# A change to a kernel

A Trainium2 kernel in raw Bass. Each change is traced through the code before it is run; then its result is given, and at the end why.

## The kernel

This version passes the check below.

~~~python
import concourse.bass as bass
from concourse import mybir
from contextlib import ExitStack
F32 = mybir.dt.float32
U32 = mybir.dt.uint32
ALU = mybir.AluOpType
ACT = mybir.ActivationFunctionType
AX_X = mybir.AxisListType.X
P = 128
BANK = 512
QUAD = 32
U_TILES = 3
W_SLOTS = 3
SLOTS = 8
T_LAG = 3
S_LAG = 3
V_LAG = 1
H_LAG = 3
GROUP_LAG = 3
TURN_FROM, TURN_BACK = 11, 6
LATE_UNITS = 14
SHARES = [(0, 1.0, 0.0, 0.0, 0.0), (14, 0.6, 0.28, 0.12, 0.0), (140, 0.52, 0.28, 0.0, 0.2)]
def cut_units(N, E, BB):
    owed = {by: 0.0 for by in "TSVH"}
    units, stretches = [], []
    def add(**d):
        at = [x for x in SHARES if x[0] <= len(units)][-1][1:]
        for by, share in zip("TSVH", at):
            owed[by] += share
        if d["by"] != "C":
            owed[d["by"]] -= 1
        else:
            owed["T"] -= 1
        units.append(dict(d, q=len(stretches) - 1))
    for s in range(2):
        for n in range(N // 2):
            stretches.append({"s": s, "n": n, "first": len(units), "w": 0 if n % 2 == 0 else 3 * E})
            if n % 2:
                add(s=s, n=n, by="C")
            many = n - n % 2
            for m in range(0, many, 4):
                if many - m < 4:
                    add(s=s, n=n, by="T", m=m)
                    continue
                at = [x for x in SHARES if x[0] <= len(units)][-1][1:]
                last = n == N // 2 - 1 and m + 8 > many - 4
                if last or owed["T"] + at[0] >= 1 or at[0] == 1:
                    add(s=s, n=n, by="T", m=m)
                    add(s=s, n=n, by="T", m=m + 2)
                else:
                    for c in range(2):
                        at = [x for x in SHARES if x[0] <= len(units)][-1][1:]
                        by = max([by for by, share in zip("SVH", at[1:]) if share > 0], key=lambda by: owed[by])
                        add(s=s, n=n, by=by, m=m, c=2 * s + c)
            stretches[-1]["end"] = len(units)
    for s in range(2):
        turned = [d for d in units if d["s"] == s and d["by"] in "TC"]
        groups = -(-(len(turned) + E // 8) // (QUAD // 2))
        for x, d in enumerate(turned):
            at = groups * (QUAD // 2) - len(turned) + x
            d["g"], d["r"] = divmod(at, QUAD // 2)
        flat = {}
        for d in units:
            if d["s"] == s and d["by"] not in "TC":
                d["z"] = flat.setdefault((d["n"], d["m"]), 16 * len(flat))
    return units, stretches
def group_counts(units, s):
    turned = 1 + max(d["g"] for d in units if d["s"] == s and d["by"] in "TC")
    flat = max([16 + d["z"] for d in units if d["s"] == s and d["by"] not in "TC"] + [0])
    return turned, flat
def cluster_pairs(n):
    a = 2 * n - 2
    return [((a, a + 1), (a + 1, a + 2)), ((a + 2, a), (a + 3, a)), ((a + 2, a + 3), (a + 3, a + 1))]
def tower_rows(N, E, BB, DC):
    units = cut_units(N, E, BB)[0]
    rows = []
    for s in range(2):
        turned, flat = group_counts(units, s)
        at = [None] * (P * (turned + -(-flat // P)))
        for d in units:
            if d["s"] != s:
                continue
            if d["by"] in "TC":
                tiles = cluster_pairs(d["n"]) if d["by"] == "C" else [
                    tuple((2 * (d["m"] + x) + y, 2 * d["n"] + h) for y in range(2)) for h in range(2) for x in range(2)]
                for t, halves in enumerate(tiles):
                    for y, pair in enumerate(halves):
                        at[d["g"] * P + t * QUAD + 2 * d["r"] + y] = tuple(sorted(pair))
            else:
                for h in range(2):
                    for x in range(8):
                        at[turned * P + d["z"] + 8 * h + x] = (2 * d["m"] + x, 2 * d["n"] + h)
        for x in range(DC):
            assert at[x] is None
            at[x] = x
        rows.append(at)
    return rows
def pairwise_tower_kernel(nc, dense_ctx, ids, tables, param, W_top1, b_top1, W_top2, b_top2, W_top3, out):
    B, N = ids.shape
    E = tables[0].shape[1]
    BB = B // P
    HALVES = 2
    PER = BB // HALVES
    PB = PER * P
    NC = N // 2
    DC = dense_ctx.shape[0] // 2
    H1, H2 = W_top2.shape
    M1, M2 = H1 // P, H2 // P
    ROOMS = 2
    assert 2 * E == P and BB == 4 and 2 * PB == BANK and N % 4 == 0 and DC == QUAD // 2 and M1 == 4 and M2 == 2
    units, stretches = cut_units(N, E, BB)
    NU, NQ = len(units), len(stretches)
    counts = [group_counts(units, s) for s in range(HALVES)]
    G = [t + -(-f // P) for t, f in counts]
    ZF = max(f for t, f in counts)
    def is_turned(u):
        return units[u]["by"] in "TC"
    def done_by(kinds, u):
        return sum(1 for x in units[:u + 1] if x["by"] in kinds)
    def rows_of(s, g):
        return P if g < counts[s][0] else min(P, counts[s][1] - (g - counts[s][0]) * P)
    def members(s, g):
        t = counts[s][0]
        return [u for u in range(NU) if units[u]["s"] == s and
                (units[u]["g"] == g if is_turned(u) else g >= t and units[u]["z"] // P == g - t)]
    def tiles_of(u):
        return range(3 if units[u]["by"] == "C" else 4)
    sum_at = {}
    after = 0
    turned_units = [u for u in range(NU) if is_turned(u)]
    for x, u in enumerate(turned_units):
        d = units[u]
        new = x > 0 and (d["s"], d["g"]) != (units[turned_units[x - 1]]["s"], units[turned_units[x - 1]]["g"])
        after = max(after, u + T_LAG + (GROUP_LAG if new else 0))
        if x + 1 < len(turned_units) and d["s"] == 0:
            after = min(after, NU - 1)
        sum_at.setdefault(after, []).append(u)
    summed_at = {u: at for at, us in sum_at.items() for u in us}
    def group_end(s, g):
        if g < counts[s][0]:
            return max(summed_at[u] for u in members(s, g))
        return max(u + {"S": S_LAG + 4, "V": V_LAG, "H": H_LAG}[units[u]["by"]] for u in members(s, g))
    early = [g for g in range(G[1]) if group_end(1, g) <= NU - LATE_UNITS]
    late = sorted([g for g in range(G[1]) if g not in early], key=lambda g: group_end(1, g))
    assert late[-1] == counts[1][0] - 1
    bank_at = {}
    taken = set()
    def place(u, what, step=1):
        while u in taken:
            u += 1
        taken.add(u)
        bank_at.setdefault(min(u, NU), []).append(what)
        return u + step
    for q in range(1, NQ):
        n = stretches[q]["n"]
        at = stretches[q]["first"]
        if q >= TURN_FROM:
            at = max(at - TURN_BACK, 0)
        if n == 0 and stretches[q]["s"] == 1:
            at = stretches[q + 1]["first"] - TURN_BACK - 2
        if q < TURN_FROM:
            bank_at.setdefault(at, []).append(("x", stretches[q]["s"], n))
            taken.add(at)
        else:
            place(at, ("x", stretches[q]["s"], n))
    after = 0
    for g in sorted(range(counts[0][0], G[0]), key=lambda g: group_end(0, g)):
        after = place(max(after, group_end(0, g) + 1), ("group", 0, g))
    after = max(after, max(group_end(0, g) for g in range(G[0])) + 2)
    for m in range(M1):
        after = place(after, ("layer1", 0, m), 3)
    reload_after = after
    for m in range(M2):
        after = place(after, ("layer2", 0, m), 3)
    after = place(after, ("layer3", 0, 0))
    assert reload_after < min(group_end(1, g) for g in range(G[1]) if g >= ROOMS)
    def room(s, g):
        return g if s == 0 else (G[0] + g) % (max(G) + ROOMS)
    after = 0
    for g in sorted([g for g in early if g >= counts[1][0]], key=lambda g: group_end(1, g)):
        after = place(max(after, group_end(1, g) + 1), ("group", 1, g))
    after = max([after] + [group_end(1, g) + 2 for g in early])
    for m in range(M1):
        after = place(after, ("part", 1, m), 2)
    assert after < NU
    bank_order = [("x", 0, 0)] + [e for u in range(NU + 1) for e in bank_at.get(u, [])]
    bank_count = {e: x + 1 for x, e in enumerate(bank_order)}
    emptied_at = {}
    for s in range(HALVES):
        for g in range(counts[s][0]):
            emptied_at.setdefault(group_end(s, g), []).append((s, g))
    zbank_order = [e for u in range(2 * NU) for e in emptied_at.get(u, [])]
    zbank_count = {e: x + 1 for x, e in enumerate(zbank_order)}
    reduce_at = {}
    for u in range(NU):
        if units[u]["by"] in "VH":
            reduce_at.setdefault(min(u + (V_LAG if units[u]["by"] == "V" else H_LAG), NU - 1), []).append(u)
    with ExitStack() as ctx:
        def sb(name, shape, dt=F32):
            return ctx.enter_context(nc.sbuf_tensor(name, shape, dt))
        def ps(name, shape):
            return ctx.enter_context(nc.psum_tensor(name, shape, F32))
        def sem(name):
            return ctx.enter_context(nc.semaphore(name))
        WIDE = max(x["w"] + (x["n"] - x["n"] % 2) * P for x in stretches)
        rows_id = sb("rows_id", [P, BB, N], ids.dtype)
        emb = sb("emb", [P, BB, N, E])
        xT = sb("xT", [P, HALVES, NC, PB])
        w = sb("w", [P, W_SLOTS, WIDE])
        prod = sb("prod", [P, SLOTS, 2 * BANK])
        z = sb("z", [P, BB, ZF])
        zT = sb("zT", [P, max(G) + ROOMS, PB])
        w1 = sb("w1", [P, max(G), H1])
        w2 = sb("w2", [P, M1, H2])
        w3 = sb("w3", [P, M2])
        b1 = sb("b1", [P, M1])
        b2 = sb("b2", [P, M2])
        dense = sb("dense", [QUAD, B])
        h1 = sb("h1", [P, M1, PB])
        h2 = sb("h2", [P, M2, PB])
        yT = sb("yT", [1, B])
        ident = sb("ident", [P, P])
        sel = sb("sel", [P, 2 * QUAD - 2])
        upsum = [ps(f"upsum{t}", [P, 2, BANK]) for t in range(U_TILES)]
        abank = ps("abank", [P, BANK])
        zbank = ps("zbank", [P, BANK])
        ids_in = sem("ids_in")
        weights_in = sem("weights_in")
        w1_in = sem("w1_in")
        gathered = [[sem(f"gathered{s}_{n}") for n in range(NC)] for s in range(HALVES)]
        w_in = [sem(f"w_in{t}") for t in range(W_SLOTS)]
        ident_zero = sem("ident_zero")
        ident_ready = sem("ident_ready")
        sel_zero = sem("sel_zero")
        sel_ready = sem("sel_ready")
        u_ready = sem("u_ready")
        multiplied = sem("multiplied")
        halved = sem("halved")
        reduced_v = sem("reduced_v")
        reduced_s = sem("reduced_s")
        summed = sem("summed")
        zbank_free = sem("zbank_free")
        abank_full = sem("abank_full")
        abank_free = sem("abank_free")
        l1_done = sem("l1_done")
        h1_ready = sem("h1_ready")
        l2_done = sem("l2_done")
        h2_ready = sem("h2_ready")
        y_done = sem("y_done")
        y_ready = sem("y_ready")
        stored = sem("stored")
        WEIGHTS = 16 * 5
        def slot(u):
            return prod[:, u % SLOTS, :]
        def z_view(u):
            d = units[u]
            return z[:, d["c"], d["z"]:d["z"] + 16]
        block = ctx.enter_context(nc.Block())
        @block.sync
        def _(sp):
            sp.dma_start(rows_id[:], ids.rearrange("(c p) f -> p c f", p=P)).then_inc(ids_in, 16)
            loads = [q for q in range(NQ) if stretches[q]["end"] > stretches[q]["first"]]
            at_param = {}
            at = 0
            for n in range(NC):
                at_param[n] = at
                at += (0 if n % 2 == 0 else 3 * E) + (n - n % 2) * P
            def load(x):
                d = stretches[loads[x]]
                cols = d["w"] + (d["n"] - d["n"] % 2) * P
                if x >= W_SLOTS:
                    sp.wait_ge(u_ready, stretches[loads[x - W_SLOTS]]["end"])
                sp.dma_start(w[:, x % W_SLOTS, 0:cols], param[:, at_param[d["n"]]:at_param[d["n"]] + cols]).then_inc(w_in[x % W_SLOTS], 16)
            for x in range(W_SLOTS):
                load(x)
            sp.dma_start(dense[:], dense_ctx).then_inc(weights_in, 16)
            sp.dma_start(b1[:], b_top1).then_inc(weights_in, 16)
            sp.dma_start(b2[:], b_top2).then_inc(weights_in, 16)
            sp.dma_start(w3[:], W_top3).then_inc(weights_in, 16)
            sp.dma_start(w2[:], W_top2.rearrange("(m p) n -> p m n", p=P)).then_inc(weights_in, 16)
            sp.dma_start(w1[:, 0:G[0], :], W_top1[0][:, 0:G[0], :]).then_inc(w1_in, 16)
            reloaded = False
            for x in range(W_SLOTS, len(loads)):
                if not reloaded and stretches[loads[x - W_SLOTS]]["end"] > reload_after:
                    sp.wait_ge(abank_full, bank_count[("layer1", 0, M1 - 1)])
                    sp.dma_start(w1[:, 0:G[1], :], W_top1[1][:, 0:G[1], :]).then_inc(w1_in, 16)
                    reloaded = True
                load(x)
            assert reloaded
            sp.wait_ge(y_ready, 1)
            sp.dma_start(out.rearrange("b o -> o b"), yT[:]).then_inc(stored, 16)
            sp.wait_ge(stored, 16)
        @block.gpsimd
        def _(pool):
            pool.memset(ident[:], 0.0).then_inc(ident_zero, 1)
            pool.wait_ge(ident_zero, 1)
            pool.affine_select(out=ident[:], in_=ident[:], compare_op=ALU.not_equal, fill=1.0, base=0,
                               pattern=[[-1, P]], channel_multiplier=1).then_inc(ident_ready, 1)
            pool.wait_ge(ids_in, 16)
            for s in range(HALVES):
                for n in range(NC):
                    for f in (2 * n, 2 * n + 1):
                        for c in range(s * PER, (s + 1) * PER):
                            pool.indirect_dma_start(
                                emb[:, c, f, :], None, tables[f],
                                bass.IndirectOffsetOnAxis(ap=rows_id[:, c, f:f + 1].bitcast(U32), axis=0),
                            ).then_inc(gathered[s][n], 16)
            for u in range(NU):
                if units[u]["by"] == "H":
                    pool.wait_ge(multiplied, u + 1)
                    p = slot(u).rearrange("p (q h f) -> p q h f", h=2, f=E // 2)
                    pool.tensor_tensor(p[:, :, 0, :], p[:, :, 0, :], p[:, :, 1, :], ALU.add).then_inc(halved, 1)
        @block.tensor
        def _(pe):
            pe.wait_ge(ident_ready, 1)
            events = [0]
            opened = {}
            def take_abank():
                if events[0]:
                    pe.wait_ge(abank_free, events[0])
                events[0] += 1
            def turn_x(s, n):
                pe.wait_ge(gathered[s][n], 16 * 2 * PER)
                take_abank()
                for c in range(PER):
                    last = pe.transpose(abank[:, c * P:(c + 1) * P],
                                        emb[:, s * PER + c, 2 * n:2 * n + 2, :].rearrange("p i e -> p (i e)"), ident[:])
                last.then_inc(abank_full, 1)
            def turn_group(s, g):
                us = members(s, g)
                for kinds, done in (("VH", reduced_v), ("S", reduced_s)):
                    mine = [u for u in us if units[u]["by"] in kinds]
                    if mine:
                        pe.wait_ge(done, done_by(kinds, mine[-1]))
                take_abank()
                at = (g - counts[s][0]) * P
                for c in range(PER):
                    last = pe.transpose(abank[0:rows_of(s, g), c * P:(c + 1) * P],
                                        z[:, s * PER + c, at:at + rows_of(s, g)], ident[:])
                last.then_inc(abank_full, 1)
            def layer1(to, s, m, groups, start, stop):
                for g in groups:
                    last = pe.matmul(to, w1[0:rows_of(s, g), g, m * P:(m + 1) * P], zT[0:rows_of(s, g), room(s, g), :],
                                     start=start and g == groups[0], stop=stop and g == groups[-1])
                return last
            def fill_abank(what, s, m):
                if what == "x":
                    turn_x(s, m)
                    return
                if what == "group":
                    turn_group(s, m)
                    return
                take_abank()
                to = abank[:, 0:PB]
                if what in ("layer1", "part") and m == 0:
                    pe.wait_ge(weights_in, WEIGHTS)
                    pe.wait_ge(w1_in, 16 * (s + 1))
                    groups = early if what == "part" else list(range(G[s]))
                    pe.wait_ge(zbank_free, max(zbank_count[(s, g)] for g in groups if g < counts[s][0]))
                if what == "layer1":
                    last = layer1(to, s, m, list(range(G[s])), True, True)
                if what == "part":
                    last = layer1(to, s, m, early, True, True)
                if what == "layer2":
                    for x in range(M1):
                        last = pe.matmul(to, w2[:, x, m * P:(m + 1) * P], h1[:, x, :], start=(x == 0), stop=(x == M1 - 1))
                if what == "layer3":
                    for x in range(M2):
                        last = pe.matmul(abank[0:1, 0:PB], w3[:, x:x + 1], h2[:, x, :], start=(x == 0), stop=(x == M2 - 1))
                last.then_inc(abank_full, 1)
            def sum_unit(u):
                d = units[u]
                s, g = d["s"], d["g"]
                pe.wait_ge(multiplied, u + 1)
                mine = [x for x in members(s, g)]
                first = {t: [x for x in mine if t in tiles_of(x)][0] for t in range(4)}
                final = {t: [x for x in mine if t in tiles_of(x)][-1] for t in range(4)}
                if u == mine[0]:
                    if zbank_count[(s, g)] > 1:
                        pe.wait_ge(zbank_free, zbank_count[(s, g)] - 1)
                    else:
                        pe.wait_ge(sel_ready, 1)
                    if g == 0:
                        pe.wait_ge(weights_in, WEIGHTS)
                        pe.matmul(zbank[0:QUAD, 0:PB], ident[0:QUAD, 0:QUAD], dense[:, s * PB:(s + 1) * PB], start=True, stop=False)
                for t in tiles_of(u):
                    last = pe.matmul(zbank[t * QUAD:(t + 1) * QUAD, 0:PB], sel[:, QUAD - 2 - 2 * d["r"]:2 * QUAD - 2 - 2 * d["r"]],
                                     slot(u)[:, t * PB:(t + 1) * PB], start=(u == first[t] and not (g == 0 and t == 0)),
                                     stop=(u == final[t]))
                last.then_inc(summed, 1)
            def cluster(u):
                d = units[u]
                s, n = d["s"], d["n"]
                t = upsum[u % U_TILES]
                lo, hi = slice(0, E), slice(E, 2 * E)
                ws = w[:, x_load % W_SLOTS, :]
                pe.matmul(t[:, 0, PB:2 * PB], ws[lo, E:3 * E], xT[lo, s, n - 1, :], start=True, stop=True)
                pe.matmul(t[0:E, 1, 0:PB], ws[hi, E:2 * E], xT[hi, s, n, :], start=True, stop=True)
                pe.matmul(t[E:2 * E, 0, 0:PB], ws[lo, 0:E], xT[lo, s, n, :], start=True, stop=True)
                pe.matmul(t[E:2 * E, 1, 0:PB], ws[hi, 2 * E:3 * E], xT[hi, s, n - 1, :], start=True, stop=True)
                return pe.matmul(t[0:E, 0, 0:PB], ws[hi, 0:E], xT[hi, s, n - 1, :], start=True, stop=True)
            x_load = -1
            turn_x(0, 0)
            for u in range(NU):
                d = units[u]
                for what, s, m in bank_at.get(u, []):
                    fill_abank(what, s, m)
                s, n = d["s"], d["n"]
                if u == stretches[d["q"]]["first"]:
                    x_load += 1
                    pe.wait_ge(abank_free, bank_count[("x", s, n)])
                    pe.wait_ge(w_in[x_load % W_SLOTS], 16 * (x_load // W_SLOTS + 1))
                if u >= U_TILES:
                    pe.wait_ge(multiplied, u - U_TILES + 1)
                if d["by"] == "C":
                    last = cluster(u)
                else:
                    base = stretches[d["q"]]["w"] + d["m"] * P
                    many = 2 if d["by"] == "T" else 1
                    for x in range(many):
                        for h in range(2):
                            rows = slice(h * E, (h + 1) * E)
                            if d["by"] == "T":
                                last = pe.matmul(upsum[u % U_TILES][:, h, x * PB:(x + 1) * PB],
                                                 w[rows, x_load % W_SLOTS, base + x * P:base + (x + 1) * P], xT[rows, s, n, :],
                                                 start=True, stop=True)
                            else:
                                at = (d["c"] - s * PER) * P
                                last = pe.matmul(upsum[u % U_TILES][:, h, :], xT[rows, s, n, at:at + P],
                                                 w[rows, x_load % W_SLOTS, base:base + BANK], start=True, stop=True)
                last.then_inc(u_ready, 1)
                for x in sum_at.get(u, []):
                    sum_unit(x)
            s = HALVES - 1
            homes = [(abank[:, 0:PB], None)] + [(upsum[x % U_TILES][:, h, 0:PB], x) for x, h in ((NU - 3, 0), (NU - 3, 1), (NU - 2, 0))]
            pe.wait_ge(abank_free, events[0])
            def lay_out(m):
                to, x = homes[m]
                if x is not None:
                    pe.wait_ge(multiplied, x + 1)
                pe.matmul(to, ident[:], h1[:, m, :], start=True, stop=False)
            flat_late = [g for g in late if g >= counts[s][0]]
            for g in flat_late:
                turn_group(s, g)
            if flat_late:
                pe.wait_ge(abank_free, events[0])
            rest = [x for at in sorted(sum_at) if at >= NU for x in sum_at[at]]
            for x in rest[:-1]:
                sum_unit(x)
            for m in range(M1):
                lay_out(m)
            sum_unit(rest[-1])
            pe.wait_ge(zbank_free, len(zbank_order))
            for m in range(M1):
                layer1(homes[m][0], s, m, late, False, True).then_inc(l1_done, 1)
            last_tile = upsum[(NU - 1) % U_TILES]
            for m in range(M1):
                pe.wait_ge(h1_ready, m + 1)
                for x in range(M2):
                    last = pe.matmul(last_tile[:, x, 0:PB], w2[:, m, x * P:(x + 1) * P], h1[:, m, :],
                                     start=(m == 0), stop=(m == M1 - 1))
                    if m == M1 - 1:
                        last.then_inc(l2_done, 1)
            for x in range(M2):
                pe.wait_ge(h2_ready, x + 1)
                last = pe.matmul(zbank[0:1, 0:PB], w3[:, x:x + 1], h2[:, x, :], start=(x == 0), stop=(x == M2 - 1))
            last.then_inc(y_done, 1)
        @block.vector
        def _(dve):
            dve.memset(sel[:], 0.0).then_inc(sel_zero, 1)
            dve.wait_ge(sel_zero, 1)
            dve.memset(sel[0:E, QUAD - 2:QUAD - 1], 1.0)
            dve.memset(sel[E:2 * E, QUAD - 1:QUAD], 1.0).then_inc(sel_ready, 1)
            def reduce(u):
                if units[u]["by"] == "H":
                    dve.wait_ge(halved, done_by("H", u))
                    v = slot(u).rearrange("p (q h f) -> p q h f", h=2, f=E // 2)[:, :, 0, :]
                else:
                    dve.wait_ge(multiplied, u + 1)
                    v = slot(u).rearrange("p (q f) -> p q f", f=E)
                dve.tensor_reduce(z_view(u), v, AX_X, ALU.add).then_inc(reduced_v, 1)
            for u in range(NU):
                d = units[u]
                s, n = d["s"], d["n"]
                if u >= SLOTS:
                    x = u - SLOTS
                    by = units[x]["by"]
                    if by in "TC":
                        dve.wait_ge(summed, done_by("TC", x))
                    elif by == "S":
                        dve.wait_ge(reduced_s, done_by("S", x))
                    else:
                        dve.wait_ge(reduced_v, done_by("VH", x))
                dve.wait_ge(u_ready, u + 1)
                t = upsum[u % U_TILES]
                to = slot(u)
                if d["by"] == "C":
                    dve.tensor_tensor(to[:, 0:2 * PB], t[:, 0, :], xT[:, s, n - 1:n + 1, :].rearrange("p m b -> p (m b)"), ALU.mult)
                    dve.tensor_tensor(to[:, 2 * PB:3 * PB], t[:, 1, 0:PB], xT[:, s, n, :], ALU.mult).then_inc(multiplied, 1)
                else:
                    if d["by"] == "T":
                        f = xT[:, s:s + 1, d["m"]:d["m"] + 2, :].rearrange("p s m b -> p s (m b)")
                    else:
                        f = emb[:, d["c"]:d["c"] + 1, 2 * d["m"]:2 * d["m"] + 8, :].rearrange("p c j f -> p c (j f)")
                    dve.tensor_tensor(to.rearrange("p (h q) -> p h q", h=2), t[:], f.broadcast_to([P, 2, BANK]),
                                      ALU.mult).then_inc(multiplied, 1)
                for x in reduce_at.get(u, []):
                    reduce(x)
        @block.scalar
        def _(act):
            events = [0]
            emptied = [0]
            def empty_abank(what, s, m):
                events[0] += 1
                act.wait_ge(abank_full, events[0])
                if what == "x":
                    act.activation(xT[:, s, m, :], abank[:, 0:PB], ACT.Copy).then_inc(abank_free, 1)
                if what == "group":
                    act.activation(zT[0:rows_of(s, m), room(s, m), :], abank[0:rows_of(s, m), 0:PB], ACT.Copy).then_inc(abank_free, 1)
                if what == "part":
                    act.activation(h1[:, m, :], abank[:, 0:PB], ACT.Identity, bias=b1[:, m:m + 1]).then_inc(abank_free, 1)
                if what == "layer1":
                    act.activation(h1[:, m, :], abank[:, 0:PB], ACT.Relu, bias=b1[:, m:m + 1]).then_inc(abank_free, 1)
                if what == "layer2":
                    act.activation(h2[:, m, :], abank[:, 0:PB], ACT.Relu, bias=b2[:, m:m + 1]).then_inc(abank_free, 1)
                if what == "layer3":
                    act.activation(yT[:, s * PB:(s + 1) * PB], abank[0:1, 0:PB], ACT.Copy).then_inc(abank_free, 1)
            def empty_zbank(s, g):
                emptied[0] += 1
                act.wait_ge(summed, done_by("TC", members(s, g)[-1]))
                act.activation(zT[:, room(s, g), :], zbank[:, 0:PB], ACT.Copy).then_inc(zbank_free, 1)
            def reduce(u):
                ring = slot(u)
                act.wait_ge(multiplied, u + 1)
                for x in range(16):
                    last = act.activation(ring[:, x * E:(x + 1) * E], ring[:, x * E:(x + 1) * E], ACT.Copy,
                                          accum_out=z_view(u)[:, x:x + 1])
                last.then_inc(reduced_s, 1)
            empty_abank("x", 0, 0)
            for u in range(NU + S_LAG):
                for what, s, m in bank_at.get(u, []):
                    empty_abank(what, s, m)
                for s, g in emptied_at.get(u, []):
                    if u < NU:
                        empty_zbank(s, g)
                if u >= S_LAG and units[u - S_LAG]["by"] == "S":
                    reduce(u - S_LAG)
            s = HALVES - 1
            for g in [g for g in late if g >= counts[s][0]]:
                empty_abank("group", s, g)
            empty_zbank(s, counts[s][0] - 1)
            homes = [abank[:, 0:PB]] + [upsum[x % U_TILES][:, h, 0:PB] for x, h in ((NU - 3, 0), (NU - 3, 1), (NU - 2, 0))]
            for m in range(M1):
                act.wait_ge(l1_done, m + 1)
                act.activation(h1[:, m, :], homes[m], ACT.Relu).then_inc(h1_ready, 1)
            for x in range(M2):
                act.wait_ge(l2_done, x + 1)
                act.activation(h2[:, x, :], upsum[(NU - 1) % U_TILES][:, x, 0:PB], ACT.Relu, bias=b2[:, x:x + 1]).then_inc(h2_ready, 1)
            act.wait_ge(y_done, 1)
            act.activation(yT[:, s * PB:(s + 1) * PB], zbank[0:1, 0:PB], ACT.Copy).then_inc(y_ready, 1)
def kernel(**inputs):
    import numpy as np
    import concourse.bacc as bacc
    from concourse.bass_utils import run_bass_kernel_spmd
    nc = bacc.Bacc("TRN2", target_bir_lowering=False, num_devices=1)
    arrays = {}
    def give(name, a):
        a = np.ascontiguousarray(a)
        arrays[name] = a
        return nc.dram_tensor(name, a.shape, mybir.dt.from_np(a.dtype), kind="ExternalInput").ap()
    named = {n: give(n, inputs[n]) for n in ("ids", "W_top2")}
    for n in ("b_top1", "b_top2", "W_top3"):
        named[n] = give(n, np.asarray(inputs[n]).reshape(-1, P).T)
    B, N = inputs["ids"].shape
    E = inputs["tbl_0"].shape[1]
    NP = N * (N - 1) // 2
    tables = [give(f"tbl_{f}", inputs[f"tbl_{f}"]) for f in range(N)]
    dense = np.asarray(inputs["dense_ctx"])
    DC = dense.shape[1]
    named["dense_ctx"] = give("dense_ctx", np.concatenate([dense.T, np.zeros_like(dense.T)], axis=0))
    def pair(i, j):
        return i * (N - 1) - i * (i - 1) // 2 + j - i - 1
    w1 = np.asarray(inputs["W_top1"])
    by_half = tower_rows(N, E, B // P, DC)
    groups = max(len(at) for at in by_half) // P
    parts = np.zeros((2, groups * P, w1.shape[1]), w1.dtype)
    for s, at in enumerate(by_half):
        for row, x in enumerate(at):
            if x is not None:
                parts[s, row] = w1[NP + x] if isinstance(x, int) else w1[pair(*x)]
    named["W_top1"] = give("W_top1", parts.reshape(2, groups, P, -1).transpose(0, 2, 1, 3))
    by_f = np.asarray(inputs["L0_rec_param"])
    parts = []
    for n in range(N // 2):
        if n % 2:
            tile = np.zeros((2 * E, 3 * E), by_f.dtype)
            (a0, a1), (b0, b1), (c0, c1) = cluster_pairs(n)
            for (mult, other), rows, cols in ((a0, E, 0), (a1, 0, 0), (b0, 0, E), (b1, 0, 2 * E), (c0, E, E), (c1, E, 2 * E)):
                m = by_f[:, pair(min(mult, other), max(mult, other)), :]
                tile[rows:rows + E, cols:cols + E] = m if other > mult else m.T
            parts.append(tile)
        many = 2 * (n - n % 2)
        part = np.zeros((2, E, many, E), by_f.dtype)
        for h in range(2):
            for j in range(many):
                part[h, :, j, :] = by_f[:, pair(j, 2 * n + h), :]
        parts.append(part.reshape(2 * E, -1))
    param = give("param", np.concatenate(parts, axis=1))
    out = nc.dram_tensor("out", (B, 1), F32, kind="ExternalOutput").ap()
    pairwise_tower_kernel(nc, tables=tables, param=param, out=out, **named)
    r = run_bass_kernel_spmd(nc, [arrays], core_ids=[0])
    return r.results[0]["out"]
~~~

## The check

Each version is built for the chip and then run in the instruction-level simulator with its race detector on. The run must end, and the outputs must be finite and agree with the reference within bounds. A version can fail by a data race, a semaphore race, a deadlock, NaN or inf, wrong values, a read of memory that it has not written, or a refusal by the build. The simulator fills memory that was never written with NaN and refuses most reads of bytes that still belong to an earlier tile.

## Change 1, to the kernel above

~~~diff
--- before.py
+++ after.py
@@ -9,6 +9,7 @@
 P = 128
 BANK = 512
 QUAD = 32
+DENSE = 16
 U_TILES = 3
 W_SLOTS = 3
 SLOTS = 8
@@ -17,12 +18,16 @@
 V_LAG = 1
 H_LAG = 3
 GROUP_LAG = 3
-TURN_FROM, TURN_BACK = 11, 6
+PAIR_LAG = 2
+TURN_FROM, TURN_BACK = 8, 6
+COPIED_BY_SCALAR, EMPTY_BACK = 4, 2
+NO_SCALAR = 12
 LATE_UNITS = 14
-SHARES = [(0, 1.0, 0.0, 0.0, 0.0), (14, 0.6, 0.28, 0.12, 0.0), (140, 0.52, 0.28, 0.0, 0.2)]
+SHARES = [(0, 0.58, 0.32, 0.1, 0.0), (112, 0.4, 0.3, 0.08, 0.22), (130, 0.4, 0.3, 0.0, 0.3)]
 def cut_units(N, E, BB):
     owed = {by: 0.0 for by in "TSVH"}
     units, stretches = [], []
+    total = 2 * sum((n - n % 2 + 2) // 4 * 2 - (n - n % 2) // 2 % 2 + n % 2 for n in range(N // 2))
     def add(**d):
         at = [x for x in SHARES if x[0] <= len(units)][-1][1:]
         for by, share in zip("TSVH", at):
@@ -44,25 +49,27 @@
                     continue
                 at = [x for x in SHARES if x[0] <= len(units)][-1][1:]
                 last = n == N // 2 - 1 and m + 8 > many - 4
-                if last or owed["T"] + at[0] >= 1 or at[0] == 1:
+                if last or owed["T"] + at[0] >= 1:
                     add(s=s, n=n, by="T", m=m)
                     add(s=s, n=n, by="T", m=m + 2)
                 else:
                     for c in range(2):
                         at = [x for x in SHARES if x[0] <= len(units)][-1][1:]
-                        by = max([by for by, share in zip("SVH", at[1:]) if share > 0], key=lambda by: owed[by])
+                        may = [by for by, share in zip("SVH", at[1:]) if share > 0 and (by != "S" or len(units) < total - NO_SCALAR)]
+                        by = max(may, key=lambda by: owed[by])
                         add(s=s, n=n, by=by, m=m, c=2 * s + c)
             stretches[-1]["end"] = len(units)
+    assert len(units) == total
     for s in range(2):
         turned = [d for d in units if d["s"] == s and d["by"] in "TC"]
-        groups = -(-(len(turned) + E // 8) // (QUAD // 2))
+        groups = -(-len(turned) // (QUAD // 2))
         for x, d in enumerate(turned):
             at = groups * (QUAD // 2) - len(turned) + x
             d["g"], d["r"] = divmod(at, QUAD // 2)
         flat = {}
         for d in units:
             if d["s"] == s and d["by"] not in "TC":
-                d["z"] = flat.setdefault((d["n"], d["m"]), 16 * len(flat))
+                d["z"] = flat.setdefault((d["n"], d["m"]), DENSE + 16 * len(flat))
     return units, stretches
 def group_counts(units, s):
     turned = 1 + max(d["g"] for d in units if d["s"] == s and d["by"] in "TC")
@@ -71,7 +78,7 @@
 def cluster_pairs(n):
     a = 2 * n - 2
     return [((a, a + 1), (a + 1, a + 2)), ((a + 2, a), (a + 3, a)), ((a + 2, a + 3), (a + 3, a + 1))]
-def tower_rows(N, E, BB, DC):
+def tower_rows(N, E, BB):
     units = cut_units(N, E, BB)[0]
     rows = []
     for s in range(2):
@@ -90,9 +97,8 @@
                 for h in range(2):
                     for x in range(8):
                         at[turned * P + d["z"] + 8 * h + x] = (2 * d["m"] + x, 2 * d["n"] + h)
-        for x in range(DC):
-            assert at[x] is None
-            at[x] = x
+        for x in range(DENSE):
+            at[turned * P + x] = x
         rows.append(at)
     return rows
 def pairwise_tower_kernel(nc, dense_ctx, ids, tables, param, W_top1, b_top1, W_top2, b_top2, W_top3, out):
@@ -103,11 +109,10 @@
     PER = BB // HALVES
     PB = PER * P
     NC = N // 2
-    DC = dense_ctx.shape[0] // 2
     H1, H2 = W_top2.shape
     M1, M2 = H1 // P, H2 // P
     ROOMS = 2
-    assert 2 * E == P and BB == 4 and 2 * PB == BANK and N % 4 == 0 and DC == QUAD // 2 and M1 == 4 and M2 == 2
+    assert 2 * E == P and BB == 4 and 2 * PB == BANK and N % 4 == 0 and dense_ctx.shape[1] == DENSE and M1 == 4 and M2 == 2
     units, stretches = cut_units(N, E, BB)
     NU, NQ = len(units), len(stretches)
     counts = [group_counts(units, s) for s in range(HALVES)]
@@ -126,20 +131,28 @@
     def tiles_of(u):
         return range(3 if units[u]["by"] == "C" else 4)
     sum_at = {}
-    after = 0
-    turned_units = [u for u in range(NU) if is_turned(u)]
-    for x, u in enumerate(turned_units):
-        d = units[u]
-        new = x > 0 and (d["s"], d["g"]) != (units[turned_units[x - 1]]["s"], units[turned_units[x - 1]]["g"])
-        after = max(after, u + T_LAG + (GROUP_LAG if new else 0))
-        if x + 1 < len(turned_units) and d["s"] == 0:
-            after = min(after, NU - 1)
-        sum_at.setdefault(after, []).append(u)
+    waiting = [u for u in range(NU) if is_turned(u)]
+    opened, closed_at = None, -GROUP_LAG
+    for at in range(NU + 2 * SLOTS):
+        now = []
+        for u in waiting[:2]:
+            group = (units[u]["s"], units[u]["g"])
+            if at < u + T_LAG or group != opened and (now or at < closed_at + GROUP_LAG):
+                break
+            now.append(u)
+            opened = group
+            if u == [x for x in range(NU) if is_turned(x) and (units[x]["s"], units[x]["g"]) == group][-1]:
+                closed_at = at
+        if len(now) == 2 or now and (at >= now[0] + T_LAG + PAIR_LAG or closed_at == at):
+            sum_at[at] = now
+            waiting = waiting[len(now):]
+        elif closed_at == at:
+            closed_at = -GROUP_LAG
     summed_at = {u: at for at, us in sum_at.items() for u in us}
     def group_end(s, g):
         if g < counts[s][0]:
             return max(summed_at[u] for u in members(s, g))
-        return max(u + {"S": S_LAG + 4, "V": V_LAG, "H": H_LAG}[units[u]["by"]] for u in members(s, g))
+        return max(u + {"S": S_LAG + 5, "V": V_LAG + 3, "H": H_LAG + 3}[units[u]["by"]] for u in members(s, g))
     early = [g for g in range(G[1]) if group_end(1, g) <= NU - LATE_UNITS]
     late = sorted([g for g in range(G[1]) if g not in early], key=lambda g: group_end(1, g))
     assert late[-1] == counts[1][0] - 1
@@ -183,8 +196,23 @@
     for m in range(M1):
         after = place(after, ("part", 1, m), 2)
     assert after < NU
+    for g in sorted([g for g in late if g >= counts[1][0]], key=lambda g: group_end(1, g)):
+        if max(after, group_end(1, g)) < NU - 1:
+            after = place(max(after, group_end(1, g)), ("group", 1, g))
+            assert after < NU
     bank_order = [("x", 0, 0)] + [e for u in range(NU + 1) for e in bank_at.get(u, [])]
     bank_count = {e: x + 1 for x, e in enumerate(bank_order)}
+    in_the_end = [g for g in late if g >= counts[1][0] and ("group", 1, g) not in bank_count]
+    def by_scalar(e):
+        return e[0] == "x" and e[1] == 0 and e[2] < COPIED_BY_SCALAR
+    vector_at = {}
+    after = 0
+    for u in range(NU + 1):
+        for e in bank_at.get(u, []):
+            if not by_scalar(e):
+                at_once = e[0] == "x" and e[1] == 0 and e[2] < TURN_FROM
+                after = max(after, u if at_once else u - EMPTY_BACK)
+                vector_at.setdefault(min(after, NU), []).append(e)
     emptied_at = {}
     for s in range(HALVES):
         for g in range(counts[s][0]):
@@ -215,7 +243,6 @@
         w3 = sb("w3", [P, M2])
         b1 = sb("b1", [P, M1])
         b2 = sb("b2", [P, M2])
-        dense = sb("dense", [QUAD, B])
         h1 = sb("h1", [P, M1, PB])
         h2 = sb("h2", [P, M2, PB])
         yT = sb("yT", [1, B])
@@ -226,6 +253,7 @@
         zbank = ps("zbank", [P, BANK])
         ids_in = sem("ids_in")
         weights_in = sem("weights_in")
+        dense_in = sem("dense_in")
         w1_in = sem("w1_in")
         gathered = [[sem(f"gathered{s}_{n}") for n in range(NC)] for s in range(HALVES)]
         w_in = [sem(f"w_in{t}") for t in range(W_SLOTS)]
@@ -249,7 +277,7 @@
         y_done = sem("y_done")
         y_ready = sem("y_ready")
         stored = sem("stored")
-        WEIGHTS = 16 * 5
+        WEIGHTS = 16 * 4
         def slot(u):
             return prod[:, u % SLOTS, :]
         def z_view(u):
@@ -273,14 +301,15 @@
                 sp.dma_start(w[:, x % W_SLOTS, 0:cols], param[:, at_param[d["n"]]:at_param[d["n"]] + cols]).then_inc(w_in[x % W_SLOTS], 16)
             for x in range(W_SLOTS):
                 load(x)
-            sp.dma_start(dense[:], dense_ctx).then_inc(weights_in, 16)
-            sp.dma_start(b1[:], b_top1).then_inc(weights_in, 16)
-            sp.dma_start(b2[:], b_top2).then_inc(weights_in, 16)
-            sp.dma_start(w3[:], W_top3).then_inc(weights_in, 16)
-            sp.dma_start(w2[:], W_top2.rearrange("(m p) n -> p m n", p=P)).then_inc(weights_in, 16)
-            sp.dma_start(w1[:, 0:G[0], :], W_top1[0][:, 0:G[0], :]).then_inc(w1_in, 16)
+            sp.dma_start(z[:, :, 0:DENSE], dense_ctx.rearrange("(c p) d -> p c d", p=P)).then_inc(dense_in, 16)
             reloaded = False
             for x in range(W_SLOTS, len(loads)):
+                if x == W_SLOTS + 6:
+                    sp.dma_start(b1[:], b_top1).then_inc(weights_in, 16)
+                    sp.dma_start(b2[:], b_top2).then_inc(weights_in, 16)
+                    sp.dma_start(w3[:], W_top3).then_inc(weights_in, 16)
+                    sp.dma_start(w2[:], W_top2.rearrange("(m p) n -> p m n", p=P)).then_inc(weights_in, 16)
+                    sp.dma_start(w1[:, 0:G[0], :], W_top1[0][:, 0:G[0], :]).then_inc(w1_in, 16)
                 if not reloaded and stretches[loads[x - W_SLOTS]]["end"] > reload_after:
                     sp.wait_ge(abank_full, bank_count[("layer1", 0, M1 - 1)])
                     sp.dma_start(w1[:, 0:G[1], :], W_top1[1][:, 0:G[1], :]).then_inc(w1_in, 16)
@@ -328,6 +357,8 @@
                 last.then_inc(abank_full, 1)
             def turn_group(s, g):
                 us = members(s, g)
+                if g == counts[s][0]:
+                    pe.wait_ge(dense_in, 16)
                 for kinds, done in (("VH", reduced_v), ("S", reduced_s)):
                     mine = [u for u in us if units[u]["by"] in kinds]
                     if mine:
@@ -380,12 +411,9 @@
                         pe.wait_ge(zbank_free, zbank_count[(s, g)] - 1)
                     else:
                         pe.wait_ge(sel_ready, 1)
-                    if g == 0:
-                        pe.wait_ge(weights_in, WEIGHTS)
-                        pe.matmul(zbank[0:QUAD, 0:PB], ident[0:QUAD, 0:QUAD], dense[:, s * PB:(s + 1) * PB], start=True, stop=False)
                 for t in tiles_of(u):
                     last = pe.matmul(zbank[t * QUAD:(t + 1) * QUAD, 0:PB], sel[:, QUAD - 2 - 2 * d["r"]:2 * QUAD - 2 - 2 * d["r"]],
-                                     slot(u)[:, t * PB:(t + 1) * PB], start=(u == first[t] and not (g == 0 and t == 0)),
+                                     slot(u)[:, t * PB:(t + 1) * PB], start=(u == first[t]),
                                      stop=(u == final[t]))
                 last.then_inc(summed, 1)
             def cluster(u):
@@ -394,10 +422,11 @@
                 t = upsum[u % U_TILES]
                 lo, hi = slice(0, E), slice(E, 2 * E)
                 ws = w[:, x_load % W_SLOTS, :]
-                pe.matmul(t[:, 0, PB:2 * PB], ws[lo, E:3 * E], xT[lo, s, n - 1, :], start=True, stop=True)
+                pe.matmul(t[0:E, 0, PB:2 * PB], ws[lo, E:2 * E], xT[lo, s, n - 1, :], start=True, stop=True)
+                pe.matmul(t[E:2 * E, 0, PB:2 * PB], ws[lo, 2 * E:3 * E], xT[lo, s, n - 1, :], start=True, stop=True)
                 pe.matmul(t[0:E, 1, 0:PB], ws[hi, E:2 * E], xT[hi, s, n, :], start=True, stop=True)
+                pe.matmul(t[E:2 * E, 1, 0:PB], ws[hi, 2 * E:3 * E], xT[hi, s, n - 1, :], start=True, stop=True)
                 pe.matmul(t[E:2 * E, 0, 0:PB], ws[lo, 0:E], xT[lo, s, n, :], start=True, stop=True)
-                pe.matmul(t[E:2 * E, 1, 0:PB], ws[hi, 2 * E:3 * E], xT[hi, s, n - 1, :], start=True, stop=True)
                 return pe.matmul(t[0:E, 0, 0:PB], ws[hi, 0:E], xT[hi, s, n - 1, :], start=True, stop=True)
             x_load = -1
             turn_x(0, 0)
@@ -433,22 +462,22 @@
                     sum_unit(x)
             s = HALVES - 1
             homes = [(abank[:, 0:PB], None)] + [(upsum[x % U_TILES][:, h, 0:PB], x) for x, h in ((NU - 3, 0), (NU - 3, 1), (NU - 2, 0))]
-            pe.wait_ge(abank_free, events[0])
             def lay_out(m):
                 to, x = homes[m]
                 if x is not None:
                     pe.wait_ge(multiplied, x + 1)
                 pe.matmul(to, ident[:], h1[:, m, :], start=True, stop=False)
-            flat_late = [g for g in late if g >= counts[s][0]]
-            for g in flat_late:
+            for g in in_the_end:
                 turn_group(s, g)
-            if flat_late:
-                pe.wait_ge(abank_free, events[0])
+            pe.wait_ge(abank_free, events[0])
             rest = [x for at in sorted(sum_at) if at >= NU for x in sum_at[at]]
-            for x in rest[:-1]:
+            for x in rest[:-2]:
                 sum_unit(x)
-            for m in range(M1):
+            for m in range(M1 - 1):
                 lay_out(m)
+            for x in rest[-2:-1]:
+                sum_unit(x)
+            lay_out(M1 - 1)
             sum_unit(rest[-1])
             pe.wait_ge(zbank_free, len(zbank_order))
             for m in range(M1):
@@ -479,7 +508,24 @@
                     dve.wait_ge(multiplied, u + 1)
                     v = slot(u).rearrange("p (q f) -> p q f", f=E)
                 dve.tensor_reduce(z_view(u), v, AX_X, ALU.add).then_inc(reduced_v, 1)
+            def empty_abank(what, s, m):
+                dve.wait_ge(abank_full, bank_count[(what, s, m)])
+                v = abank[:, 0:PB]
+                if what == "x":
+                    dve.tensor_copy(xT[:, s, m, :], v).then_inc(abank_free, 1)
+                if what == "group":
+                    dve.tensor_copy(zT[0:rows_of(s, m), room(s, m), :], abank[0:rows_of(s, m), 0:PB]).then_inc(abank_free, 1)
+                if what == "part":
+                    dve.tensor_scalar(h1[:, m, :], v, b1[:, m:m + 1], None, ALU.add).then_inc(abank_free, 1)
+                if what == "layer1":
+                    dve.tensor_scalar(h1[:, m, :], v, b1[:, m:m + 1], 0.0, ALU.add, ALU.max).then_inc(abank_free, 1)
+                if what == "layer2":
+                    dve.tensor_scalar(h2[:, m, :], v, b2[:, m:m + 1], 0.0, ALU.add, ALU.max).then_inc(abank_free, 1)
+                if what == "layer3":
+                    dve.tensor_copy(yT[:, s * PB:(s + 1) * PB], abank[0:1, 0:PB]).then_inc(abank_free, 1)
             for u in range(NU):
+                for what, s, m in vector_at.get(u, []):
+                    empty_abank(what, s, m)
                 d = units[u]
                 s, n = d["s"], d["n"]
                 if u >= SLOTS:
@@ -506,25 +552,17 @@
                                       ALU.mult).then_inc(multiplied, 1)
                 for x in reduce_at.get(u, []):
                     reduce(x)
+            for what, s, m in vector_at.get(NU, []):
+                empty_abank(what, s, m)
+            for g in in_the_end:
+                dve.wait_ge(abank_full, len(bank_order) + 1 + in_the_end.index(g))
+                dve.tensor_copy(zT[0:rows_of(1, g), room(1, g), :], abank[0:rows_of(1, g), 0:PB]).then_inc(abank_free, 1)
         @block.scalar
         def _(act):
-            events = [0]
             emptied = [0]
-            def empty_abank(what, s, m):
-                events[0] += 1
-                act.wait_ge(abank_full, events[0])
-                if what == "x":
-                    act.activation(xT[:, s, m, :], abank[:, 0:PB], ACT.Copy).then_inc(abank_free, 1)
-                if what == "group":
-                    act.activation(zT[0:rows_of(s, m), room(s, m), :], abank[0:rows_of(s, m), 0:PB], ACT.Copy).then_inc(abank_free, 1)
-                if what == "part":
-                    act.activation(h1[:, m, :], abank[:, 0:PB], ACT.Identity, bias=b1[:, m:m + 1]).then_inc(abank_free, 1)
-                if what == "layer1":
-                    act.activation(h1[:, m, :], abank[:, 0:PB], ACT.Relu, bias=b1[:, m:m + 1]).then_inc(abank_free, 1)
-                if what == "layer2":
-                    act.activation(h2[:, m, :], abank[:, 0:PB], ACT.Relu, bias=b2[:, m:m + 1]).then_inc(abank_free, 1)
-                if what == "layer3":
-                    act.activation(yT[:, s * PB:(s + 1) * PB], abank[0:1, 0:PB], ACT.Copy).then_inc(abank_free, 1)
+            def copy_turn(s, n):
+                act.wait_ge(abank_full, bank_count[("x", s, n)])
+                act.activation(xT[:, s, n, :], abank[:, 0:PB], ACT.Copy).then_inc(abank_free, 1)
             def empty_zbank(s, g):
                 emptied[0] += 1
                 act.wait_ge(summed, done_by("TC", members(s, g)[-1]))
@@ -536,18 +574,17 @@
                     last = act.activation(ring[:, x * E:(x + 1) * E], ring[:, x * E:(x + 1) * E], ACT.Copy,
                                           accum_out=z_view(u)[:, x:x + 1])
                 last.then_inc(reduced_s, 1)
-            empty_abank("x", 0, 0)
+            copy_turn(0, 0)
             for u in range(NU + S_LAG):
-                for what, s, m in bank_at.get(u, []):
-                    empty_abank(what, s, m)
+                for e in bank_at.get(u, []):
+                    if by_scalar(e):
+                        copy_turn(*e[1:])
                 for s, g in emptied_at.get(u, []):
                     if u < NU:
                         empty_zbank(s, g)
                 if u >= S_LAG and units[u - S_LAG]["by"] == "S":
                     reduce(u - S_LAG)
             s = HALVES - 1
-            for g in [g for g in late if g >= counts[s][0]]:
-                empty_abank("group", s, g)
             empty_zbank(s, counts[s][0] - 1)
             homes = [abank[:, 0:PB]] + [upsum[x % U_TILES][:, h, 0:PB] for x, h in ((NU - 3, 0), (NU - 3, 1), (NU - 2, 0))]
             for m in range(M1):
@@ -568,20 +605,17 @@
         a = np.ascontiguousarray(a)
         arrays[name] = a
         return nc.dram_tensor(name, a.shape, mybir.dt.from_np(a.dtype), kind="ExternalInput").ap()
-    named = {n: give(n, inputs[n]) for n in ("ids", "W_top2")}
+    named = {n: give(n, inputs[n]) for n in ("ids", "dense_ctx", "W_top2")}
     for n in ("b_top1", "b_top2", "W_top3"):
         named[n] = give(n, np.asarray(inputs[n]).reshape(-1, P).T)
     B, N = inputs["ids"].shape
     E = inputs["tbl_0"].shape[1]
     NP = N * (N - 1) // 2
     tables = [give(f"tbl_{f}", inputs[f"tbl_{f}"]) for f in range(N)]
-    dense = np.asarray(inputs["dense_ctx"])
-    DC = dense.shape[1]
-    named["dense_ctx"] = give("dense_ctx", np.concatenate([dense.T, np.zeros_like(dense.T)], axis=0))
     def pair(i, j):
         return i * (N - 1) - i * (i - 1) // 2 + j - i - 1
     w1 = np.asarray(inputs["W_top1"])
-    by_half = tower_rows(N, E, B // P, DC)
+    by_half = tower_rows(N, E, B // P)
     groups = max(len(at) for at in by_half) // P
     parts = np.zeros((2, groups * P, w1.shape[1]), w1.dtype)
     for s, at in enumerate(by_half):
~~~

### Trace

1. The hunks in order.
- Constants: `DENSE`, `PAIR_LAG`, `TURN_FROM = 8`, `COPIED_BY_SCALAR, EMPTY_BACK = 4, 2`, `NO_SCALAR`, new `SHARES`.
- `cut_units`: `total` and its assert, a filter on S, a new `groups`, `z` offsets starting at `DENSE`.
- `tower_rows`: dense rows move to the first flat group.
- `sum_at` is rebuilt in pairs; flat lags in `group_end` grow.
- Late flat groups are placed in the loop; `in_the_end`, `by_scalar`, `vector_at` are new.
- `dense` is removed, `dense_in` added, `WEIGHTS = 64`.
- Sync: dense goes into `z[:, :, 0:DENSE]`; weight loads move to `x == W_SLOTS + 6`.
- Tensor: `turn_group` waits on `dense_in`; the dense matmul goes; `cluster` is split and reordered; the tail is reordered.
- Vector: `empty_abank` moves here, driven by `vector_at`.
- Scalar: of the old `empty_abank` only `copy_turn` for `("x", 0, n<4)` remains.
- Host: `dense_ctx` is passed unchanged.

2. `total`. Per stretch, with `many = n - n % 2`, each step of `range(0, many, 4)` adds 2 units, or 1 when `many - m < 4`. For many = 2 the formula gives 2 − 1 = 1; many = 4 gives 2; many = 6 gives 4 − 1 = 3; many = 8 gives 4. These equal the loop's counts, so the assert holds. The input shapes are not printed, so N is not known.

3. First units, for either `SHARES`. Stretch 0 has none. u0 = C (n=1); u1 = T (n=2, m=0); u2 = C and u3 = T (n=3). So `first` is 0, 1, 2, 4 for q = 1, 2, 3, 4. Stretch 4 adds u4, u5; stretch 5 adds u6 (C), u7, u8; stretch 6 adds u9..u11; stretch 7 adds u12..u15; stretch 8 starts at 16. `bank_at` holds ("x",0,1) at 0, ("x",0,2) at 1, ("x",0,3) at 2, ("x",0,4) at 4, ("x",0,5) at 6, ("x",0,6) at 9, ("x",0,7) at 12. With `TURN_FROM = 8`, ("x",0,8) is placed at 16 − 6 = 10, before ("x",0,7) in `bank_order`. Counts: x0..x6 are 1..7, x8 is 8, x7 is 9.

4. `vector_at`. x4 at 4, x5 at 6, x6 at 9. For x8, `after = max(9, 10 - 2) = 9`, so it follows x6 at 9. x7 at 12. Vector order matches `bank_order`. `abank_free` now has two incrementing engines, but each fill waits `abank_free >= events[0]` and each emptying waits `abank_full >= bank_count`, so increments form one chain and each value has one source.

5. Can vector wait for a fill that needs later vector work? At vector u=9, x8 needs tensor to reach the start of unit 10. Before that, tensor passes `pe.wait_ge(multiplied, u - U_TILES + 1)` for u=9 (needs 7) and `sum_unit` at times ≤ 9, for units ≤ 6 (`multiplied >= 7`). Vector has done units 0..8, so 9 is reached. In general a fill at u is emptied at vector time ≥ u − 2, when `multiplied = u - 2`; tensor up to unit u−1 needs at most u − 3. Unit 9 itself waits `abank_free >= 7`, met by the x6 copy just ahead. A stretch start at u−1 needs its x event, which is earlier in bank order and so earlier on vector. No cycle here.

6. Vector reads of `xT` that vector itself wrote. At u=4 the `tensor_copy` writes `xT[:, 0, 4, :]` and increments `abank_free`; tensor waits that count, runs unit 4, increments `u_ready`; vector waits `u_ready >= 5` before the multiply. The Trainium skill, "VectorE: DVE Perf Modes", warns that same-engine read-after-write needs a semaphore; this chain through tensor supplies one. A unit of stretch n reads only `xT` at n or below, whose stretch starts tensor has already passed.

7. `turn_group` for flat groups. Placed at `group_end + 1` for s=0 and early groups, at `group_end` for late ones. For the late case with the last V member v: fill at ≥ v + 4, vector empties at ≥ v + 2, and `reduce(v)` sits at the end of vector time v + 1. For H member h: fill ≥ h + 6, emptied ≥ h + 4, reduce at h + 3. Both reduces come before the vector wait. For S member x: scalar reduces at time x + 3, after `empty_zbank` calls at times ≤ x + 3, whose sums tensor issues before x + 8. No cycle.

8. The delayed sums against slot reuse. Vector unit u + 8 waits `summed` for u; tensor at time t waits `multiplied >= t - 2`, so the sum must come by time u + 10. A lone unit sums by u + 5. For a new group: if the previous group closes at C, the sum is at C + 3 or later. The closing unit p fires when `closed_at == at`, near p + 3 to p + 5, so the new first unit (≥ p + 1) sums by about p + 10, that is u + 9 at worst when it then waits for a pair; `at >= now[0] + 5` already holds then, so about u + 7. The backlog drains at two a step. A subtle branch: when `now` is empty, `closed_at == at` cannot hold. The bound is kept.

9. `zbank`. With the dense matmul gone, `start=(u == first[t])` opens each quadrant tile t, and a `start` clears only its own quadrant, per the Trainium skill, "PSUM — Partial Sum Buffer". A group consisting only of C units would break `first[3]`; the first group of each half holds `len(turned) - 16(groups-1)` units, beginning with u0 = C. If that remainder is 1, the build raises; this depends on N and cannot be settled from the printed lines.

10. Dense. The DMA writes `z[:, :, 0:16]`; `pe.wait_ge(dense_in, 16)` precedes the transposes of group `counts[s][0]`. `rows_of` covers `16 + z`, and `z_view` starts at 16, so nothing overlaps. `members` uses `z // P`; blocks of 16 do not straddle 128.

11. Weights. Four DMAs on `weights_in` give 64. Vector reads `b1`, `b2` after `abank_full`, which follows tensor's `pe.wait_ge(weights_in, WEIGHTS)` at m == 0. The first `w1` load (x = 9) precedes the reload in queue order, and the reload waits on layer1, which waited `w1_in >= 16`.

12. `cluster`. Bank 0 now gets two lo matmuls, then hi matmuls into bank 1, then lo into bank 0 partitions 64..127, then hi into bank 0 partitions 0..63. The last two are different row tiles in one bank but different quadrants. The first lo write to partitions 0..63 of bank 0 and the last hi write share quadrants, with four matmuls between; the Trainium skill, "TensorE: Matmul & The Clock Gate", says matmuls start and end in program order, yet tiles overlap. The old kernel had this pair with three between; the change widens the gap, so it adds no exposure. Every column read by vector is written with `start=True`.

13. Tail. `pe.wait_ge(abank_free, events[0])` now follows the `in_the_end` turns, each of which calls `take_abank`; it covers the "part" writes of `h1` and frees `abank`. Vector's tail counts `len(bank_order) + 1 + index` match. `yT` half 0 is written by vector and ordered to the store through `abank_free`, `y_done`, `y_ready`. `rest[-1]` needs a sum at ≥ NU: the last T unit sums at ≥ NU + 2. Scalar empties only one `zbank` group after the loop; `late[-1]` asserts it is the last turned one.

14. Weighing. No fault follows from the printed lines. The riskiest new access is vector emptying `abank` two units ahead of its fill, closed by `U_TILES` and `T_LAG` of 3 in step 5. Remaining risks are shape-dependent: the schedule asserts, the `zT` room reuse, and SBUF growth from `G`, none formable without N. The forecast is a pass.

Verdict before the run: it passes the check (chance of passing: 66 in 100).

### Result

The version failed with a data race.

~~~text
PsumBankConflict: PSUM bank conflict (core 0): PE WRITE(upsum0) and the earlier PE WRITE(upsum0) both use PSUM bank 0, partitions 0-31, and nothing orders them: the earlier instruction is PE instruction #5 and engine PE is only synchronized with PE instructions through #4. PSUM collision: two Tensor Engine matmuls from different row tiles (stationary operands at SBUF partitions 0 and 64, tiling mode 64x64) write the same PSUM bank quadrant (partitions 0-63 and 0-63) without ordering. The PE array runs different row tiles of one tiling mode concurrently; on trn2 this is NRT error 1004 (PSUM_COLLISION) at 4 or more fp32 columns per matmul and silently wrong sums at 1-2 columns.
Prior Instruction I-689 :  PE Matmult wait:S[w_in0]>=16 out=[dt.float32@upsum0_set+256:[[1024, 64], [1, 256]]] in=[dt.float32@xT_set:[[10240, 64], [1, 256]], dt.float32@w_set+64:[[7488, 64], [1, 64]]] start_tensor_calc=True stop_tensor_calc=True tile_size=(64, 64) tile_position=(0, 0) 
Current Instruction I-694 :  PE Matmult out=[dt.float32@upsum0_set:[[1024, 64], [1, 256]]] in=[dt.float32@xT_set+655360:[[10240, 64], [1, 256]], dt.float32@w_set+479232:[[7488, 64], [1, 64]]] start_tensor_calc=True stop_tensor_calc=True tile_size=(64, 64) tile_position=(64, 0)  update:S[u_ready]++1
~~~

## Trying a fix

Two matmuls of `cluster` for unit 0 collide. The prior, I-689, writes `upsum0_set+256` from rows `lo` at tile_position (0, 0): the new first line, `t[0:E, 0, PB:2 * PB]`. The current, I-694, writes `upsum0_set` from rows `hi` at (64, 0): the returned line. Both fill bank 0, partitions 0-63, in 64x64 mode, and no wait separates them. Splitting the 128-column first matmul put both into one tiling mode, whose row tiles run concurrently; step 12 saw the pair but counted distance as protection. A repair can supply a wait or an explicit drain, a mode change, or one row half per bank quadrant. Exchanging pairs (a+2, a) and (a+2, a+3) between the second and third tiles gives the last and keeps the split; host labels must follow.

~~~diff
--- before.py
+++ after.py
@@ -78,5 +78,5 @@
 def cluster_pairs(n):
     a = 2 * n - 2
-    return [((a, a + 1), (a + 1, a + 2)), ((a + 2, a), (a + 3, a)), ((a + 2, a + 3), (a + 3, a + 1))]
+    return [((a, a + 1), (a + 1, a + 2)), ((a + 2, a + 3), (a + 3, a)), ((a + 2, a), (a + 3, a + 1))]
 def tower_rows(N, E, BB):
     units = cut_units(N, E, BB)[0]
@@ -423,7 +423,7 @@
                 lo, hi = slice(0, E), slice(E, 2 * E)
                 ws = w[:, x_load % W_SLOTS, :]
-                pe.matmul(t[0:E, 0, PB:2 * PB], ws[lo, E:2 * E], xT[lo, s, n - 1, :], start=True, stop=True)
+                pe.matmul(t[0:E, 0, PB:2 * PB], ws[hi, E:2 * E], xT[hi, s, n, :], start=True, stop=True)
                 pe.matmul(t[E:2 * E, 0, PB:2 * PB], ws[lo, 2 * E:3 * E], xT[lo, s, n - 1, :], start=True, stop=True)
-                pe.matmul(t[0:E, 1, 0:PB], ws[hi, E:2 * E], xT[hi, s, n, :], start=True, stop=True)
+                pe.matmul(t[0:E, 1, 0:PB], ws[lo, E:2 * E], xT[lo, s, n - 1, :], start=True, stop=True)
                 pe.matmul(t[E:2 * E, 1, 0:PB], ws[hi, 2 * E:3 * E], xT[hi, s, n - 1, :], start=True, stop=True)
                 pe.matmul(t[E:2 * E, 0, 0:PB], ws[lo, 0:E], xT[lo, s, n, :], start=True, stop=True)
@@ -630,5 +630,5 @@
             tile = np.zeros((2 * E, 3 * E), by_f.dtype)
             (a0, a1), (b0, b1), (c0, c1) = cluster_pairs(n)
-            for (mult, other), rows, cols in ((a0, E, 0), (a1, 0, 0), (b0, 0, E), (b1, 0, 2 * E), (c0, E, E), (c1, E, 2 * E)):
+            for (mult, other), rows, cols in ((a0, E, 0), (a1, 0, 0), (b0, E, E), (b1, 0, 2 * E), (c0, 0, E), (c1, E, 2 * E)):
                 m = by_f[:, pair(min(mult, other), max(mult, other)), :]
                 tile[rows:rows + E, cols:cols + E] = m if other > mult else m.T
~~~

Bank 0 now takes only `hi` rows into partitions 0-63 and only `lo` rows into 64-127; bank 1 takes the reverse. No quadrant is shared by two row tiles of a cluster. The multiplier of each tile is unchanged, the weight tile holds the same values, and `tower_rows` follows `cluster_pairs`, so the sums should keep their rows. No memory or count changes. The main risk is a later fault in the new schedule that this early stop hid. Chance of passing: 77 in 100.

The patched version passed the check.

The pass confirms that the message's collision is gone and that no second fault lay behind it in the check; the patched version was not run on a chip. The patch cures the fault: each bank quadrant takes one row half per cluster, without a new wait, and the 64-column split stays. The four edits form one relabelling and were tested only together. Two sums of each cluster do change quadrants of `zbank`, that of (a+2, a) from the second to the third and that of (a+2, a+3) from the third to the second; `tower_rows` moves their rows of `W_top1` with them, so each sum still meets its own weights.

## Why change 1 failed

The rule stands in the message: two matmuls from different row tiles of one tiling mode must not write one bank and quadrant unordered, and disjoint columns do not help. Before the change, the closing `hi` matmul's partner was 64 rows by 128 columns, another mode, which this rule does not cover.

A chip is at risk: the message gives error 1004 from 4 columns up, and these matmuls write 256. Whether the matmuls in between prevent the overlap there was not run.

The trace in hindsight. Step 12 dismissed the pair with "The old kernel had this pair with three between; the change widens the gap, so it adds no exposure." That took the pair to be unchanged and distance to order matmuls.

The pair had changed. The old first matmul wrote `t[:, 0, PB:2 * PB]` from `ws[lo, E:3 * E]`, 128 columns wide, and the old `cluster` had no two row tiles of one mode in one quadrant. The step conceded "yet tiles overlap" and still closed on a comparison with the passing code, without working out the modes or applying the row-tile rule.

Step 14's "No fault follows from the printed lines" is false as a result. The counts of steps 2 to 4 recount correctly.

To carry over. When a matmul is split or its stationary operand changes shape, work out its tiling mode again and list, per PSUM bank and quadrant, the row tile of every matmul that writes it. Two row tiles of one mode there need a real wait or an explicit drain, or separate banks or quadrants; matmuls of that mode issued in between are not an ordering.
